# A change to a kernel

A Trainium2 kernel in raw Bass. Each change is traced through the code before it is run; then its result is given, and at the end why.

## The inputs

From the reference program:

~~~python
kernel_name = 'mk_perceiver_d2_seqx_r8_e2c65c'
~~~

The reference program's inputs, by name, type and shape:

~~~text
x: float32 [4, 128, 128]
ctx_1024: float32 [4, 2048, 128]
L0_xattn_Wq: float32 [128, 128]
L0_xattn_bq: float32 [128]
L0_xattn_Wk: float32 [128, 128]
L0_xattn_bk: float32 [128]
L0_xattn_Wv: float32 [128, 128]
L0_xattn_bv: float32 [128]
L0_xattn_Wo: float32 [128, 128]
L0_xattn_bo: float32 [128]
L0_attn_W_in: float32 [128, 512]
L0_attn_conv_w: float32 [256, 1, 4]
L0_attn_conv_b: float32 [256]
L0_attn_W_x: float32 [256, 40]
L0_attn_W_dt: float32 [8, 256]
L0_attn_b_dt: float32 [256]
L0_attn_A_log: float32 [256, 16]
L0_attn_D: float32 [256]
L0_attn_W_out: float32 [256, 128]
L0_ffn_w_gate: float32 [512, 128]
L0_ffn_w_up: float32 [512, 128]
L0_ffn_w_down: float32 [128, 512]
L1_xattn_Wg: float32 [128, 128]
L1_xattn_bg: float32 [128]
L1_xattn_Wo: float32 [128, 128]
L1_xattn_bo: float32 [128]
L1_attn_w_qkv: float32 [384, 128]
L1_attn_w_proj: float32 [128, 128]
L1_attn_b_proj: float32 [128]
L1_attn_rel_bias_table: float32 [32, 16]
L1_ffn_W1: float32 [512, 128]
L1_ffn_b1: float32 [512]
L1_ffn_W2: float32 [128, 512]
L1_ffn_b2: float32 [128]
~~~

## The kernel

This version passes the check below. Parts that the changes do not touch are left out, as marked.

~~~python
from contextlib import ExitStack
import concourse.bass as bass
from concourse import mybir
ALU = mybir.AluOpType
ACT = mybir.ActivationFunctionType
F32 = mybir.dt.float32
BF16 = mybir.dt.bfloat16
AX = mybir.AxisListType.X
P = 128
NB = 4
D = 128
T = NB * P
NH, HD = 16, 8
HG = 4
# ... lines 15 to 17 left out
DH = 2
NS = 16
DTR = 8
CONV = 4
INNER = 512
IC = INNER // P
# ... lines 24 to 31 left out
BC = 2 * NS
DBC = 3 * BC + DTR
EARLY = [("x", T), ("ident", P), ("wqT", D), ("wkT", D), ("wvT", D)]
COLS = [("bq", 1), ("bk", 1), ("bv", 1), ("head_mask", HG), ("conv_b", DH), ("b_dt", DH), ("d_skip", DH),
        ("a_log", DH * NS), ("b1", IC), ("bg", 1), ("one_hot", BC), ("woT", D), ("head_rows", D)]
LATE = [("w_in", 4 * P), ("w_x", DH * DBC), ("w_dt", DH * P), ("w_out", DH * D), ("w_gateT", INNER),
        ("w_upT", INNER), ("w_downT", INNER), ("w1T", INNER), ("w2T", INNER), ("wgT", D), ("wo1", D),
        ("wqkvT", 3 * D), ("w_projT", D), ("bias_table", NH), ("bias_hot", 2 * P)]
ROWS = ["bo0", "bo1", "b_proj", "b2"]
LAG = 2
RING = 5
INVERSE, INVERSE_T, VALUES, SCALE, PROJECT, ADD, RSTD, NORM, TURN = 6, 7, 8, 9, 10, 11, 11, 12, 13
def due(t, stage):
# ... lines 45 to 51 stand in the diff
FILLS = {"early_in": 20, "bc_parts": 16, "hidden": 12, "hidden_rest": 12, "swiglu_out": 4}
SSM_GROUPS = [(0, 2, [(1, 0), (1, 2 * P)], (0, 0)), (2, 3, [(2, 0), (2, P)], (2, 2 * P)),
              (3, 4, [(3, 0), (5, 0)], (4, 0))]
def places(fields):
    at, out = 0, {}
    for name, width in fields:
        out[name] = (at, at + width)
        at += width
    return out, at
def two_layers(nc, early, cols, late, rows, ctx_T, taps, ctx, out):
    st = ExitStack()
    with st:
        def sb(name, shape, dt=F32):
            return st.enter_context(nc.sbuf_tensor(name, shape, dt))
        def sem(name):
            return st.enter_context(nc.semaphore(name))
# ... lines 68 to 78 left out
        def L(name):
            return late_sb[:, la[name][0]:la[name][1]]
        def row(name):
            return rows_sb[:, ROWS.index(name), :]
        ident = E("ident")
# ... lines 84 to 87 left out
        bias_dram = nc.dram_tensor("bias_scratch", (NH, P * (REL + 2)), F32)
        X = [E("x").rearrange("p (b d) -> p b d", b=NB)]
        X += [sb(f"x{i}", [P, NB, D])[:, :, :] for i in range(1, 7)]
        xb = sb("xb", [P, NB, D])
# ... lines 92 to 96 left out
        xn_T = sb("xn_T", [P, T])
# ... lines 98 to 101 left out
        one_hot_b = sb("one_hot_b", [P, BC], BF16)
        v_T = sb("v_T", [P, P])
        k_T = sb("k_T", [P, T])
        v_heads = sb("v_heads", [P, NB, HG, NG, HG, HD])
        neg_max = sb("neg_max", [P, 4, HG])
        probs = sb("probs", [P, 4, HG, P])
# ... lines 108 to 114 left out
        def turn(branch, shape, dt=F32, at=None):
            size = 1
            for n in shape:
                size *= n
            words = size if dt == F32 else size // 2
            at = used.get(branch, 0) if at is None else at
            used[branch] = at + words
            assert used[branch] <= REGION, (branch, used[branch])
            flat = region[:, at:at + words]
            if dt != F32:
                flat = flat.bitcast(dt)
            if len(shape) == 1:
                return flat
            names = "abcdef"[:len(shape)]
            return flat.rearrange(f"p ({' '.join(names)}) -> p {' '.join(names)}", **dict(zip(names, shape)))
        decay = turn("ssm", [NDA, T])
        wz = turn("heads", [2, HG, NG, HG, HD], at=used["ssm"])
        u = turn("ssm", [DH, T])
        gate = turn("ssm", [DH, T])
        bc_parts = sb("bc_parts", [3 * BC, T], BF16)
        delta = turn("ssm", [DH, T])
        du = turn("ssm", [DH, T])
        a_neg = sb("a_neg", [P, DH, NS])
        loop_at = used["ssm"]
        w_tap = turn("ssm", [CONV, DH * P])
        xn_pad = turn("ssm", [NB, CONV - 1 + P])
        used["ssm"] = loop_at + 4 * T
        sp = turn("ssm", [DH, 3, T])
# ... lines 143 to 155 stand in the diff
        w_tmp = sb("w_tmp", [P, INNER])
        q_heads = turn("heads", [HG, T], at=8960)
        probs_T = turn("heads", [2 * NG, HG, P])
        w_names = ["w_gateT", "w_upT", "w_downT", "w1T", "w2T"]
        wq = [sb(f"wq_{n}", [P, INNER], BF16) for n in w_names]
        w_pair = sb("w_pair", [2, 1])
        w_diag = sb("w_diag", [2, 2])
        q_abs = sb("q_abs", [P, NB])
        q_step = sb("q_step", [P, NB])
        q_inv = sb("q_inv", [P, NB])
        q_mul = sb("q_mul", [P, NB])
        q_gate = sb("q_gate", [P, NB])
        q_up = sb("q_up", [P, NB])
        q_rnd = turn("swiglu", [NB, D])
        xq = sb("xq", [P, NB, D], BF16)
        xq_T = sb("xq_T", [P, T], BF16)
        sw = turn("swiglu", [NB, INNER])
        hid = turn("swiglu", [NB, INNER])
# ... lines 174 to 178 left out
        h_rnd = turn("swiglu", [NB, INNER])
        hq = turn("swiglu", [NB, INNER], BF16)
        hq_T = turn("swiglu", [NB, IC, P], BF16)
        neg_biased = turn("self", [3, HG, P])
# ... lines 183 to 190 left out
        p2 = turn("gated", [2, 4, 512])
        p2_T = turn("gated", [4, 4, P])
        mix_T = turn("gated", [2, P])
        g_T = turn("gated", [T])
        rel_bias = turn("gated", [NH, P])
        ext = sb("ext", [P, 2, 2, IC])
        ext_row = sb("ext_row", [2 * IC, 2])
        ident_255 = sb("ident_255", [2 * IC, 2 * IC])
        neg_round = sb("neg_round", [P, 1])
        rng = sb("rng", [P, 2, 2])
        zs = sb("zs", [P, 2, 8])
        t1 = turn("mlp", [T])
        t2 = turn("mlp", [T])
        h_T = turn("mlp", [IC, T])
        h_r1 = turn("mlp", [IC, T])
        h_r2 = turn("mlp", [IC, T])
# ... lines 207 to 217 stand in the diff
            return bank[b - 2][:, 0:P]
        def sums_bank(v):
            return bank[2 if v == 2 * NB - 1 else 7]
        def turned_xn(n, b):
            at = bank[[7 - b % 2 * 4, 6 if b else 7, 5 + b % 2, 7 if b == 3 else b][n]]
            return at[:, 3 * P:4 * P] if n == 1 else at[:, b * P:b * P + P]
        def turned_xq(b):
            return bank[0 if b % 2 else 7][:, 0:P // 2].bitcast(BF16)
        def kv_bank(v, i):
            return bank[4 if v == 0 and i == 1 else 6]
        def v_tok_at(v):
            return bank[6 if v else 4][:, 2 * P:3 * P]
        names = """taps_in early_in cols_in late_in rows_in bias_out bias_in stored consts ones_set eps_set act_step dve_step
# ... lines 231 to 237 stand in the diff
        S = {n: sem("s_" + n) for n in names}
# ... lines 239 to 244 stand in the diff
        @block.sync
        def _(sp_):
            sp_.dma_start(early_sb[:, :], early).then_inc(S["early_in"], 16)
            for half, here in ((slice(0, NC // 2), ctx_T_in[0]), (slice(NC // 2, NC), ctx_T_rest_in)):
                sp_.dma_start(ctx_T_sb[:, 0, half, :], ctx_T[0][:, half, :]).then_inc(here, 16)
            sp_.dma_start(cols_sb[:, :], cols).then_inc(S["cols_in"], 16)
            for b in range(1, NB):
                sp_.dma_start(ctx_T_sb[:, b, :, :], ctx_T[b]).then_inc(ctx_T_in[b], 16)
            sp_.dma_start(rows_sb[:, :, :].rearrange("p r d -> p (r d)"),
                          rows.partition_broadcast(P)).then_inc(S["rows_in"], 16)
            sp_.dma_start(late_sb[:, :], late).then_inc(S["late_in"], 16)
# ... lines 256 to 261 stand in the diff
            sp_.dma_start(skewed, bias_vec[:, None, 0:REL].to_broadcast([NH, P, REL])).then_inc(S["bias_out"], 16)
            sp_.wait_ge(S["bias_out"], 16)
            sp_.wait_ge(S["x_ready"], 3 * NB)
            by_query = bass.AP(bias_dram, P - 1, [[REL + 1, P], [P * (REL + 2), NH], [1, P]])
            sp_.dma_start(rel_bias[:, :, :], by_query).then_inc(S["bias_in"], 16)
            for b in (0, 2):
                sp_.wait_ge(S["x_ready"], 5 * NB + b + 1)
                sp_.dma_start(out[b], X[6][:, b, :]).then_inc(S["stored"], 16)
            sp_.wait_ge(S["stored"], 16 * NB)
        @block.gpsimd
        def _(pool):
# ... lines 273 to 279 left out
            done(pool.memset(v_heads[:, :, :, :, :, :].rearrange("p b j g k d -> p (b j g k d)"), 0.0), "pads")
            done(pool.memset(xn_pad[:, :, 0:CONV - 1], 0.0), "pads")
            done(pool.memset(decay[:, :, 0:T:P], 0.0), "pads")
            pool.wait_ge(S["early_in"], 16)
            for i, name in enumerate(("wkT", "wvT")):
# ... lines 285 to 287 left out
            def add_bias(i, name):
# ... lines 289 to 293 left out
                done(pool.tensor_tensor(xb[:, :, :], X[i], row(name)[:, None, :].to_broadcast([P, NB, D]), ALU.add),
# ... lines 295 to 298 left out
            for j in range(CONV):
                done(pool.tensor_tensor(w_tap[:, j, :], L("w_in")[:, 0:DH * P], w_tap[:, j, :], ALU.mult), "w_tap")
            pool.wait_ge(S["w_scaled"], 1)
            def quantise_weight(i):
# ... lines 303 to 305 left out
                link(pool.tensor_scalar(w_tmp[:, :], L(w_names[i]), w_inv[:, i:i + 1], ROUND, ALU.mult, ALU.add))
                link(pool.tensor_scalar(w_tmp[:, :], w_tmp[:, :], ROUND + top_q, ROUND - top_q, ALU.min, ALU.max))
                done(pool.tensor_scalar(wq[i][:, :], w_tmp[:, :], -ROUND, 1.0, ALU.add, ALU.mult), "w_quant")
            for i in range(3):
                quantise_weight(i)
            pool.wait_ge(S["dt_base"], 1)
            pool.wait_ge(S["sp_exp"], DH)
            done(pool.tensor_tensor(delta[:, 1, :], du[:, 1, :], sp[:, 1, 1, :], ALU.add), "delta_rest")
            pool.wait_ge(S["delta_rest"], 1)
            pool.wait_ge(S["u"], DH * len(SSM_GROUPS))
            done(pool.tensor_tensor(du[:, 1, :], delta[:, 1, :], u[:, 1, :], ALU.mult), "du_rest")
# ... lines 317 to 326 stand in the diff
            add_bias(4, "b_proj")
            add_bias(5, "b2")
        @block.scalar
        def _(act):
            steps = [0]
            def link(ins):
                done(ins, "act_step")
                steps[0] += 1
                act.wait_ge(S["act_step"], steps[0])
            def rsqrt_var(i, b):
                act.wait_ge(S["ln_mv"], NB * i + b + 1)
                link(act.activation(lnv[:, b:b + 1], mv[:, b, 1:2], ACT.Ln, bias=eps_col[:, :]))
                done(act.activation(rstd[:, b:b + 1], lnv[:, b:b + 1], ACT.Exp, scale=-0.5), "ln_rstd")
            def copy_xn_T(n, b):
                act.wait_ge(S["xnT"], NB * n + b + 1)
                dst = xn_pad[:, b, CONV - 1:] if n == 1 else xn_T[:, b * P:b * P + P]
                if n == 1:
                    act.wait_ge(S["pads"], 2)
                done(act.activation(dst, turned_xn(n, b), ACT.Copy), "xnT_sb")
            def keys(v):
                act.wait_ge(S["kv_ps"], 2 * v + 2 if v else 1)
                done(act.activation(k_T[:, v * P:v * P + P], bank[6][:, 0:P], ACT.Identity, bias=C("bk")), "k_sb")
# ... lines 349 to 367 left out
            def heads_out(v):
# ... lines 369 to 371 left out
                done(act.activation(o_T[:, :], bank[5][:, 0:P], ACT.Copy), "o_sb")
            def self_keys(b):
                act.wait_ge(S["kv_ps"], 2 * NB + 1 + b // (NB - 1))
                done(act.activation(k_T[:, b * P:b * P + P], bank[6][:, b * P:b * P + P], ACT.Copy), "k_sb")
            def attention(ph):
                for t in range(STEPS[ph]):
                    if ph == 0 and t % NG == 3 and t // NG + 1 < NB:
                        keys(t // NG + 1)
                    if t < 4 * NB:
# ... lines 381 to 388 left out
                        for j in range(HG):
                            h = HG * g + j
                            ins = act.activation(probs[:, w % 4, j, :], src[:, j, :], ACT.Exp,
                                                 bias=neg_max[:, w % 4, j:j + 1], scale=1.0 if ph == 0 else -1.0,
                                                 accum_out=row_sum[:, v % 2, h:h + 1])
                        done(ins, "probs")
# ... lines 395 to 406 left out
                    if ph == 1 and t in (1, 4, LAST_QK + 1):
                        self_keys((1, 4, LAST_QK + 1).index(t) + 1)
# ... lines 409 to 423 left out
            done(act.activation(one_hot_b[:, :], C("one_hot", 0, BC), ACT.Copy), "consts")
            done(act.activation(ident_b[:, :], ident, ACT.Copy), "consts")
            done(act.activation(ident_255[:, :], ident[0:2 * IC, 0:2 * IC], ACT.Copy, scale=INV255), "consts")
            a_rates = a_neg[:, :, :].rearrange("p a n -> p (a n)")
            link(act.activation(a_rates, C("a_log", 0, DH * NS), ACT.Exp))
            done(act.activation(a_rates, a_rates, ACT.Copy, scale=-1.0), "a_neg")
            attention(0)
            channel_inputs(0)
            channel_inputs(1)
            gates(0)
            gates(1)
            channel_inputs(2)
            gates(2)
            for hf in range(DH):
                done(act.activation(skip[:, hf, :], ident, ACT.Copy, scale=C("d_skip", hf)), "skip")
            act.wait_ge(S["dbc_ps"], 1)
            done(act.activation(dt_low[96:96 + DTR, :], bank[6][96:96 + DTR, :], ACT.Copy), "dt_sb")
            done(act.activation(bc_parts[:, :], bank[6][0:3 * BC, :], ACT.Copy), "bc_hi")
            act.preload_act_table_set("natural_log_exp_and_others")
            for hf in range(DH):
                act.wait_ge(S["dt_ps"], hf + 1)
                done(act.activation(sp[:, hf, 0, :], bank[4 + hf][:, :], ACT.Abs, bias=C("b_dt", hf)), "sp_abs")
            for hf in range(DH):
# ... lines 447 to 477 stand in the diff
                    act.wait_ge(S["state"], k - NDA + 1)
                dst = decay[:, k % NDA, :].rearrange("p (b t) -> p b t", b=NB)[:, :, 1:]
# ... lines 480 to 493 stand in the diff
            for b in range(NB):
                act.wait_ge(S["q_mul"], b // 2 + 1)
                done(act.activation(q_rnd[:, b, :], xn[:, b, :], ACT.Identity, scale=q_mul[:, b:b + 1],
                                    bias=round_col[:, :]), "q_rnd")
            def copy_xq_T(b):
                act.wait_ge(S["xqT"], b + 1)
                done(act.activation(xq_T[:, b * P:b * P + P], turned_xq(b), ACT.Copy), "xqT_sb")
            def silu(b):
                act.wait_ge(S["q_gate"], 1)
                act.wait_ge(S["gate_ps"], b + 1)
                done(act.activation(sw[:, b, :], bank[1 + b % 2][:, :], ACT.Silu, scale=q_gate[:, b:b + 1]), "silu")
# ... lines 505 to 508 left out
            def copy_hq_T(b):
                act.wait_ge(S["hqT"], b + 1)
                done(act.activation(hq_T[:, b].rearrange("p c t -> p (c t)"),
                                    bank[5 + b % 2][:, 0:256].bitcast(BF16), ACT.Copy), "hqT_sb")
# ... lines 513 to 529 left out
            def copy_g(b):
                act.wait_ge(S["g_ps"], b + 1)
                done(act.activation(g_T[:, b * P:b * P + P], bank[4 + b % 2][:, b * P:b * P + P], ACT.Copy),
# ... lines 533 to 545 left out
            def copy_mix(b):
# ... lines 547 to 549 left out
                done(act.activation(mix_T[:, b % 2, :], bank[6][:, (b % 2) * P:(b % 2) * P + P], ACT.Copy), "mix_sb")
# ... lines 551 to 572 left out
            for b in (2, 3):
                act.wait_ge(S["xn"], 5 * NB + b + 1)
                done(act.activation(X[5][:, b, :], late_proj(b), ACT.Copy), "x_ready")
# ... lines 576 to 586 left out
            for b in (1, 3):
                act.wait_ge(S["x_ready"], 5 * NB + b + 1)
                act.dma_start(out[b], X[6][:, b, :]).then_inc(S["stored"], 16)
        @block.vector
        def _(dve):
# ... lines 592 to 602 left out
            def moments(i, b):
                if i:
                    dve.wait_ge(S["x_ready"], NB * (i - 1) + b + 1)
                link(dve.bn_stats(stats[:, b, :], X[i][:, b, :]))
                done(dve.bn_aggr(mv[:, b, :], stats[:, b, :]), "ln_mv")
            def normed(i, b):
                dve.wait_ge(S["ln_rstd"], NB * i + b + 1)
                done(dve.tensor_scalar(xn[:, b, :], X[i][:, b, :], mv[:, b, 0:1], rstd[:, b:b + 1],
                                       ALU.subtract, ALU.mult), "xn")
            def place_values(b, src):
                own = bass.AP(v_heads, b * HG * NG * HG * HD,
# ... lines 614 to 618 left out
            def reduce_weight(i):
                dve.wait_ge(S["late_in"], 16)
                done(dve.tensor_reduce(w_red[:, i:i + 1], L(w_names[i]), AX, ALU.add if i < 3 else ALU.max,
                                       apply_absolute_value=True), "w_red")
            def weight_sums():
# ... lines 624 to 626 left out
                link(dve.tensor_scalar(w_scale[:, 0:3], bank[6][:, 0:3], 1.0 / (INNER * D), 1e-5, ALU.mult, ALU.max))
                done(dve.tensor_scalar(w_diag[:, :], ident[0:2, 0:2], w_pair[:, 0:1], None, ALU.mult), "w_diag")
            def weight_inverses():
                dve.wait_ge(S["w_all"], 1)
                link(dve.tensor_scalar(w_scale[:, 3:5], bank[6][:, 8:10], INV127, 1e-8, ALU.mult, ALU.max))
                done(dve.reciprocal(w_inv[:, :], w_scale[:, :]), "w_scaled")
            def queries(ph, b):
# ... lines 634 to 636 left out
                q = bank[5][:, None, cols].to_broadcast([P, HG, P])
                mask = C("head_mask", 0, HG)[:, :, None].to_broadcast([P, HG, P])
                if ph == 0:
                    ins = dve.scalar_tensor_tensor(q_heads[:, :, cols], q, C("bq"), mask, ALU.add, ALU.mult)
                else:
                    ins = dve.tensor_tensor(q_heads[:, :, cols], q, mask, ALU.mult)
# ... lines 643 to 649 left out
            def scaled(v):
# ... lines 651 to 654 left out
                done(dve.tensor_tensor(attn_T[:, v % 2, :], o_T[:, :], sums_bank(v)[:, P:2 * P], ALU.mult), "attn")
            def inverse(v):
                dve.wait_ge(S["probs"], 4 * v + 4)
# ... lines 658 to 669 left out
            def attention(ph):
                i_out = 1 if ph == 0 else 5
                for t in range(STEPS[ph]):
                    if t < 4 * NB:
                        w = ph * 16 + t
                        b, g = t // NG, t % NG
                        if ph == 0 and t == 3:
                            dve.wait_ge(S["pads"], 1)
# ... lines 678 to 680 left out
                        if ph == 0:
                            if w >= 4:
                                dve.wait_ge(S["probs"], w - 3)
                            done(dve.tensor_reduce(neg_max[:, w % 4, :], src, AX, ALU.max, negate=True), "neg_max")
                        else:
                            dve.wait_ge(S["bias_in"], 16)
                            dve.wait_ge(S["probs"], w - 2)
# ... lines 688 to 693 left out
                    if t in query_steps:
                        queries(ph, query_steps.index(t) + 1)
# ... lines 696 to 704 left out
                    if due(t, ADD) is not None:
# ... lines 706 to 709 left out
                        done(dve.tensor_tensor(X[i_out][:, b, :], bank[5][:, 2 * P:3 * P], xb[:, b, :], ALU.add),
# ... lines 711 to 739 left out
            def affine_bounds(i, w):
                z = zs[:, i, :]
                at = mark(dve.tensor_scalar(z[:, 7:8], rng[:, i, 1:2], z[:, 1:2], 255.0, ALU.mult, ALU.mult))
                done(dve.tensor_tensor(z[:, 5:6], z[:, 0:1], w_scale[:, w:w + 1], ALU.mult), "z_out")
                after(at)
                link(dve.tensor_scalar(z[:, 2:3], z[:, 7:8], ROUND, ROUND, ALU.add, ALU.max))
                link(dve.tensor_scalar(z[:, 6:7], z[:, 2:3], ROUND + 255.0, -1.0, ALU.min, ALU.mult))
                mark(dve.tensor_scalar(z[:, 3:4], z[:, 6:7], 2.0 * ROUND, None, ALU.add))
                link(dve.tensor_scalar(z[:, 4:5], z[:, 6:7], 2.0 * ROUND, 255.0, ALU.add, ALU.add))
            done(dve.memset(eps_col[:, :], EPS), "eps_set")
            link(dve.memset(round_col[:, :], ROUND))
            link(dve.memset(neg_round[:, :], -ROUND))
            dve.wait_ge(S["early_in"], 16)
            moments(0, 0)
            moments(0, 1)
            normed(0, 0)
            moments(0, 2)
            normed(0, 1)
            moments(0, 3)
            queries(0, 0)
# ... lines 760 to 765 stand in the diff
                done(dve.tensor_copy(bc_parts[0:end, :], bc_rest[0:end, :]), "bc_parts")
                dve.wait_ge(S["bc_parts"], 1 if end > BC else 2)
            for hf in range(DH):
                dve.wait_ge(S["sp_abs"], hf + 1)
                ins = dve.tensor_scalar(du[:, hf, :], bank[4 + hf][:, :], C("b_dt", hf), 0.0, ALU.add, ALU.max)
            done(ins, "dt_base")
            dve.wait_ge(S["dt_base"], 1)
            dve.wait_ge(S["sp_exp"], 1)
            done(dve.tensor_tensor(delta[:, 0, :], du[:, 0, :], sp[:, 0, 1, :], ALU.add), "delta")
            dve.wait_ge(S["delta"], 1)
            dve.wait_ge(S["u"], DH * (len(SSM_GROUPS) - 1) + 1)
# ... lines 777 to 787 stand in the diff
            for k in range(NS * DH):
                if k == 1:
                    drive(2)
                    dve.wait_ge(S["du_rest"], 1)
                    drive(1)
                if k >= 2 and k + 1 < NS * DH and (k + 1) // DH not in BY_PE:
                    drive(k + 1)
                if k // DH in BY_PE:
                    dve.wait_ge(S["drive_pe"], DH * BY_PE.index(k // DH) + k % DH + 1)
                else:
                    dve.wait_ge(S["drive"], 3 if k == 1 else drives_before(k) + 1)
                dve.wait_ge(S["decay"], k + 1)
                if k >= 3:
                    dve.wait_ge(S["read"], k - 2)
                done(dve.tensor_tensor_scan(state[:, k % 3, :], decay[:, k % NDA, :], bank[3 + k % 3][:, :], 0.0,
# ... lines 803 to 811 stand in the diff
                dve.wait_ge(S["y"], DH * (NS - 1) + hf + 1)
                done(dve.tensor_tensor(y2[:, hf, :], bank[6 + hf][:, :], gate[:, hf, :], ALU.mult), "y2")
            for b in range(NB):
                dve.wait_ge(S["out_ps"], b + 1)
                done(dve.tensor_tensor(X[2][:, b, :], bank[b][:, 0:P], X[1][:, b, :], ALU.add), "x_ready")
                moments(2, b)
            def token_steps(src, size, step, inv, mul, pair, ready, between=()):
                cols = slice(2 * pair, 2 * pair + 2)
                between = list(between) + [None] * 3
                at = mark(dve.tensor_reduce(size[:, cols], src[:, cols, :], AX, ALU.max, apply_absolute_value=True))
                if between[0]:
# ... lines 823 to 832 left out
                done(dve.tensor_scalar(mul[:, cols], inv[:, cols], 127.0, None, ALU.mult), ready)
# ... lines 834 to 841 left out
            done(dve.tensor_scalar(q_gate[:, :], q_step[:, :], w_scale[:, 0:1], INV127, ALU.mult, ALU.mult), "q_gate")
            link(dve.tensor_scalar(q_up[:, :], q_step[:, :], w_scale[:, 1:2], INV127, ALU.mult, ALU.mult))
# ... lines 844 to 846 left out
            def hidden(b):
                dve.wait_ge(S["silu"], b + 1)
                dve.wait_ge(S["up_ps"], b + 1)
                done(dve.scalar_tensor_tensor(hid[:, b, :], bank[3 + b % 2][:, :], q_up[:, b:b + 1], sw[:, b, :],
                                              ALU.mult, ALU.mult), "hid")
# ... lines 852 to 861 left out
            link(dve.tensor_scalar(h_out[:, :], h_step[:, :], w_scale[:, 2:3], INV127, ALU.mult, ALU.mult))
            rounded(2)
            rounded(3)
            for b in range(NB):
                dve.wait_ge(S["down"], b + 1)
                done(dve.scalar_tensor_tensor(X[3][:, b, :], bank[7 if b % 2 else 0][:, 0:D], h_out[:, b:b + 1],
                                              X[2][:, b, :], ALU.mult, ALU.add), "x_ready")
# ... lines 869 to 880 left out
            def finish_gated(b):
# ... lines 882 to 886 left out
                done(dve.scalar_tensor_tensor(X[4][:, b, :], bank[7][:, 128 + (b % 2) * P:256 + (b % 2) * P],
                                              inv[:, b:b + 1], xb[:, b, :], ALU.mult, ALU.add), "x_ready")
# ... lines 889 to 919 left out
            def late_normed(b):
                dve.wait_ge(S["ln_rstd"], 5 * NB + b + 1)
                done(dve.tensor_scalar(xn[:, b, :], late_proj(b), mv[:, b, 0:1], rstd[:, b:b + 1],
                                       ALU.subtract, ALU.mult), "xn")
# ... lines 924 to 940 left out
            rounded_at = mark(dve.tensor_scalar(t1, bank[6][:, :], zs[:, 0, 1:2], ROUND, ALU.mult, ALU.add))
# ... lines 942 to 952 left out
            last = IC - 1
            rounded_at = mark(dve.tensor_scalar(h_r1[:, last, :], h_T[:, last, :], zs[:, 1, 1:2], ROUND,
                                                ALU.mult, ALU.add))
            affine_bounds(1, 4)
            def clip(c):
                if c == last:
# ... lines 959 to 962 left out
                return done(ins, "h_clip") if c == last else mark(ins)
# ... lines 964 to 966 left out
            clip(last)
# ... lines 968 to 974 left out
            for b in range(NB):
                dve.wait_ge(S["down8"], b + 1)
                done(dve.scalar_tensor_tensor(X[6][:, b, :], bank[3 + b][:, 0:D], zs[:, 1, 5:6], xb[:, b, :],
                                              ALU.mult, ALU.add), "x_ready")
        @block.tensor
        def _(pe):
            def mm(dst, lhsT, rhs, start=True, stop=True):
                return pe.matmul(dst, lhsT, rhs, start=start, stop=stop)
            def turn_xn(i, n, b):
# ... lines 984 to 986 left out
                elif n == 1:
# ... lines 988 to 992 left out
                elif b >= 2:
# ... lines 994 to 996 left out
                done(pe.transpose(turned_xn(n, b), xn[:, b, :], ident), "xnT")
            def keep_warm(n, at):
                for _ in range(n):
                    mm(bank[at][:, 0:2 * P], ones[:, :].bitcast(BF16)[:, 0:P], ones[:, :].bitcast(BF16))
            def keys_values(v, i):
                if v >= 2:
                    pe.wait_ge(S["v_sb"], v)
                elif v == 1:
                    pe.wait_ge(S["k_sb"], 1)
                for j in range(HG):
                    pe.wait_ge(ctx_T_rest_in if v == 0 and j >= HG // 2 else ctx_T_in[v], 16)
                    for g in range(NG):
                        ins = mm(kv_bank(v, i)[32 * g:32 * g + 32, i * P:i * P + P],
# ... lines 1010 to 1012 left out
            def turn_values(v):
                pe.wait_ge(S["k_sb"], v + 1)
                pe.wait_ge(S["vT_sb"], v + 1)
                done(pe.transpose(v_tok_at(v), v_T[:, :], ident), "v_tok_ps")
            def weight_sums():
# ... lines 1018 to 1021 left out
                mm(bank[6][:, 0:3], ones[:, :], w_red[:, 0:3])
                pe.transpose(bank[6][0:2, P:2 * P], w_red[:, 3:5], ident)
                done(mm(bank[6][0:NH, 2 * P:4 * P], L("bias_table")[0:NBUCKET, :], L("bias_hot")[0:NBUCKET, :]), "bias_vec")
            def spread_maxima():
                pe.wait_ge(S["w_diag"], 1)
                done(mm(bank[6][:, 8:10], ones[0:2, :], w_diag[:, :]), "w_all")
            def channels(i, part):
# ... lines 1029 to 1031 left out
                if part == "gates":
                    for hf in range(DH):
                        ins = mm(bank[gate_bank][:, at + hf * n:at + hf * n + n],
                                 L("w_in")[:, (DH + hf) * P:(DH + hf + 1) * P], xn_pad[:, b0:b1, CONV - 1:])
# ... lines 1036 to 1039 left out
                for j in range(CONV):
                    ins = mm(bank[conv_bank][:, col:col + n], w_tap[:, j, part * P:part * P + P],
                             xn_pad[:, b0:b1, j:j + P], j == 0, j == CONV - 1)
                done(ins, "conv_ps")
            def self_queries_keys(b0, b1):
# ... lines 1045 to 1049 left out
                done(mm(bank[5][:, cols], L("wqkvT")[:, 0:D], xn_T[:, cols]), "q_ps")
                done(mm(bank[6][:, cols], L("wqkvT")[:, D:2 * D], xn_T[:, cols]), "kv_ps")
            def self_values():
                pe.wait_ge(S["xnT_sb"], 4 * NB)
                for b in range(NB):
                    ins = mm(bank[7][:, b * P:b * P + P], xn_T[:, b * P:b * P + P], L("wqkvT")[:, 2 * D:3 * D])
                done(ins, "v_ps")
            def turn_probs(w):
                pe.wait_ge(S["probs"], w + 1)
                for j in range(HG):
                    ins = pe.transpose(step_bank(w)[:, j * P:j * P + P], probs[:, w % 4, j, :], ident)
                done(ins, "probs_T_ps")
            def turn_inverse(ph, b):
# ... lines 1063 to 1067 left out
                elif b >= 1:
                    pe.wait_ge(S["attn"], v)
                elif ph == 1:
# ... lines 1071 to 1073 left out
                done(pe.transpose(sums_bank(v)[0:NH, 0:P], inv_sum[:, v % 2, :], ident), "invT_ps")
            def heads(ph, b):
# ... lines 1076 to 1081 left out
                elif b >= 1:
                    pe.wait_ge(S["x_ready"], (0 if ph == 0 else 4 * NB) + b)
                for j in range(HG):
                    for g in range(NG):
                        ins = mm(bank[5][32 * g:32 * g + 32, 0:P],
# ... lines 1087 to 1089 left out
            def spread_inverse(ph, b):
                v = ph * NB + b
                pe.wait_ge(S["invT_sb"], v + 1)
                done(mm(sums_bank(v)[:, P:2 * P], C("head_rows", 0, D)[0:NH, :], inv_T[:, :]), "spread_ps")
            def scores(ph, t):
# ... lines 1095 to 1102 left out
                for j in range(HG):
                    for i in range(2):
                        rows = slice(32 * (g0 + i), 32 * (g0 + i) + 32)
                        ins = mm(step_bank(t + i)[:, j * P:j * P + P], q_heads[rows, j, cols], k_T[rows, cols])
                        if j == HG - 1:
                            done(ins, "scores")
            def attention(ph):
                w_o = C("woT", 0, D) if ph == 0 else L("w_projT")
                for t in range(STEPS[ph]):
# ... lines 1112 to 1118 left out
                    if ph == 0 and t == 1:
                        pe.wait_ge(S["xnT_sb"], NB)
                        done(mm(bank[5][:, P:T], E("wqT"), xn_T[:, P:T]), "q_ps")
# ... lines 1122 to 1145 left out
                    if due(t, PROJECT) is not None:
                        v = ph * NB + due(t, PROJECT)
                        pe.wait_ge(S["attn"], v + 1)
                        done(mm(bank[5][:, 2 * P:3 * P], attn_T[:, v % 2, :], w_o), "proj")
# ... lines 1150 to 1160 left out
            done(mm(bank[5][:, 0:P], E("wqT"), xn_T[:, 0:P]), "q_ps")
# ... lines 1162 to 1165 left out
            for i, (b0, b1, _, _) in enumerate(SSM_GROUPS):
                cols = slice(b0 * P, b1 * P)
                for hf in range(DH):
                    pe.wait_ge(S["u"], DH * i + hf + 1)
                    ins = mm(bank[6][0:DBC, cols], L("w_x")[:, hf * DBC:(hf + 1) * DBC], u[:, hf, cols],
                             hf == 0, hf == DH - 1)
            done(ins, "dbc_ps")
            pe.wait_ge(S["dt_sb"], 1)
            for hf in range(DH):
                done(mm(bank[4 + hf][:, :], L("w_dt")[96:96 + DTR, hf * P:hf * P + P], dt_low[96:96 + DTR, :]), "dt_ps")
            keep_warm(FILLS["bc_parts"], 7)
# ... lines 1177 to 1208 stand in the diff
            def drive(k):
                n, hf = k // DH, k % DH
# ... lines 1211 to 1236 stand in the diff
                    pe.wait_ge(S["read_last"], 1)
                else:
                    pe.wait_ge(S["read"], k + 1)
                done(mm(bank[6 + hf][:, :], ident, read[:, k % 3, :], False, n == NS - 1), "y")
            for hf in range(DH):
                pe.wait_ge(S["y2"], hf + 1)
                for b in range(NB):
                    ins = mm(bank[b][:, 0:P], y2[:, hf, b * P:b * P + P],
                             L("w_out")[:, hf * D:hf * D + D], hf == 0, hf == DH - 1)
                    if hf == DH - 1:
                        done(ins, "out_ps")
# ... lines 1248 to 1252 left out
            def gate_up(b):
# ... lines 1254 to 1257 left out
                done(mm(bank[1 + b % 2][:, :], xq_T[:, b * P:b * P + P], wq[0][:, :]), "gate_ps")
                if b >= 2:
                    pe.wait_ge(S["hid"], b - 1)
                done(mm(bank[3 + b % 2][:, :], xq_T[:, b * P:b * P + P], wq[1][:, :]), "up_ps")
# ... lines 1262 to 1269 left out
            def down(b):
# ... lines 1271 to 1274 left out
                for c in range(IC):
                    ins = mm(bank[7 if b % 2 else 0][:, 0:D], hq_T[:, b, c, :], wq[2][:, c * P:c * P + P],
# ... lines 1277 to 1297 left out
            def gated_queries(b):
# ... lines 1299 to 1301 left out
                done(mm(bank[4 + b % 2][:, b * P:b * P + P], L("wgT"), xn_T[:, b * P:b * P + P]), "g_ps")
            def gated_scores(b, g):
                if b >= 1:
                    pe.wait_ge(S["p2"], 4 * (b - 1) + g + 1)
                done(mm(bank[g][:, :], g_T[:, b * P:b * P + P],
                        ctx_T_sb[:, b, 4 * g:4 * g + 4, :].rearrange("p c k -> p (c k)")), "g_scores")
            def mix(b, g):
# ... lines 1309 to 1313 left out
                for c in range(4):
                    ins = mm(bank[6][:, (b % 2) * P:(b % 2) * P + P], ctx_sb[:, b, HG * c + g, :], p2_T[:, w % 4, c, :],
                             g == 0 and c == 0, g == 3 and c == 3)
                done(ins, "mix")
            def project_mix(b):
# ... lines 1319 to 1323 left out
                done(mm(bank[7][:, 128 + (b % 2) * P:256 + (b % 2) * P], mix_T[:, b % 2, :], L("wo1")), "fin")
# ... lines 1325 to 1334 left out
            for b in range(NB):
                ins = mm(bank[7][:, b:b + 1], xn_T[:, b * P:b * P + P], C("bg"))
# ... lines 1337 to 1340 left out
            for b in range(NB):
                for g in range(4):
# ... lines 1343 to 1346 left out
                    for c in range(4):
                        ins = pe.transpose(bank[4 + w % 2][:, c * P:c * P + P], p2[:, b % 2, g, c * P:c * P + P], ident)
# ... lines 1349 to 1362 left out
            def late_project(b):
# ... lines 1364 to 1366 left out
                mm(late_proj(b), ident, xb[:, b, :], True, False)
                pe.wait_ge(S["attn"], v + 1)
                done(mm(late_proj(b), attn_T[:, v % 2, :], L("w_projT"), False, True), "proj")
            def turn_last_xn(b):
                pe.wait_ge(S["xn"], 5 * NB + b + 1)
                ins = pe.transpose(bank[6][:, b * P:b * P + P], xn[:, b, :], ident)
                if b == NB - 1:
                    done(ins, "xnT_all")
            def extremes(i):
                pe.wait_ge(S["ext"], NB + i)
                done(pe.transpose(bank[7][0:2 * IC, 384:512], ext[:, i, :, :].rearrange("p m c -> p (m c)"), ident),
                     "ext_ps")
                pe.wait_ge(S["ext_row"], i + 1)
                done(mm(bank[7][:, 256:256 + 2 * IC], ext_row[:, i:i + 1].to_broadcast([2 * IC, P]), ident_255[:, :]),
# ... lines 1381 to 1397 left out
            for c in range(IC):
                done(mm(bank[c][:, :], wq[3][:, c * P:c * P + P], xq_T[:, :]), "hid_ps")
            extremes(1)
            for i, c in enumerate((0, 1, IC - 1, 2)):
# ... lines 1402 to 1405 left out
                for b in range(NB):
                    ins = mm(bank[3 + b][:, 0:D], h_q[:, c, b * P:b * P + P], wq[4][:, c * P:c * P + P],
# ... lines 1408 to 1422 left out
def packed(inputs):
# ... lines 1424 to 1431 left out
    def col(v):
        return v.reshape(-1, P).T
    head_mask = np.zeros((P, HG), np.float32)
    one_hot = np.zeros((P, BC), np.float32)
    for p in range(P):
        head_mask[p, p // HD % HG] = HD ** -0.5
        if p < 3 * BC:
            one_hot[p, p % BC] = 1.0
# ... lines 1440 to 1442 left out
    w_x = a["L0_attn_W_x"]
    w_x = np.concatenate([w_x[:, DTR:]] * 3 + [w_x[:, :DTR]], 1)
    early = {"x": a["x"].transpose(1, 0, 2).reshape(P, T), "ident": np.eye(P, dtype=np.float32),
             "wqT": a["L0_xattn_Wq"].T, "wkT": a["L0_xattn_Wk"].T, "wvT": a["L0_xattn_Wv"].T}
    cols = {"bq": col(a["L0_xattn_bq"]), "bk": col(a["L0_xattn_bk"]), "bv": col(a["L0_xattn_bv"]), "head_mask": head_mask,
# ... lines 1448 to 1450 left out
            "woT": a["L0_xattn_Wo"].T, "head_rows": head_rows}
    late = {"w_in": a["L0_attn_W_in"], "w_x": by_chunk(w_x), "w_dt": rows_of(a["L0_attn_W_dt"], 96),
            "w_out": by_chunk(a["L0_attn_W_out"]), "w_gateT": a["L0_ffn_w_gate"].T, "w_upT": a["L0_ffn_w_up"].T,
            "w_downT": by_chunk(a["L0_ffn_w_down"].T), "w1T": a["L1_ffn_W1"].T, "w2T": by_chunk(a["L1_ffn_W2"].T),
            "wgT": a["L1_xattn_Wg"].T, "wo1": a["L1_xattn_Wo"], "wqkvT": a["L1_attn_w_qkv"].T,
            "w_projT": a["L1_attn_w_proj"].T, "bias_table": rows_of(a["L1_attn_rel_bias_table"]), "bias_hot": buckets()}
    rows = [a[n] for n in ("L0_xattn_bo", "L1_xattn_bo", "L1_attn_b_proj", "L1_ffn_b2")]
    context = a["ctx_1024"]
    return {
# ... lines 1460 to 1464 left out
        "taps": np.ascontiguousarray(a["L0_attn_conv_w"].reshape(DH * P, CONV).T.reshape(-1)),
        "ctx": np.ascontiguousarray(context),
    }
def kernel(**inputs):
# ... lines 1469 to 1472 left out
    args = [nc.dram_tensor(n, a.shape, mybir.dt.from_np(a.dtype), kind="ExternalInput").ap() for n, a in arrays.items()]
    out = nc.dram_tensor("out", (NB, P, D), F32, kind="ExternalOutput").ap()
# ... lines 1475 to 1477 left out
~~~

## The check

Each version is built for the chip and then run in the instruction-level simulator with its race detector on. The run must end, and the outputs must be finite and agree with the reference within bounds. A version can fail by a data race, a semaphore race, a deadlock, NaN or inf, wrong values, a read of memory that it has not written, or a refusal by the build. The simulator fills memory that was never written with NaN and refuses most reads of bytes that still belong to an earlier tile.

## Change 1, to the kernel above

~~~diff
--- before.py
+++ after.py
@@ -45,7 +45,9 @@
     b = (t - stage) // NG
     return b if (t - stage) % NG == 0 and 0 <= b < NB else None
 STEPS = NG * (NB - 1) + TURN + 1, 4 * NB
-BY_PE = tuple(range(5, NS, 2))
+BY_PE = (4, 5, 7, 8, 9, 11, 12, 13, 15)
+BY_B = tuple(n for n in range(NS) if n not in BY_PE)
+C_GROUPS = [(0, 1), (1, 2), (2, 5), (5, 8), (8, 12), (12, NS)]
 WEIGHTS = 9
 LAST_TURN, LAST_QK = 2, 6
 CHANNELS = {17: [(0, 0)], 18: [(0, 1)], 23: [(0, "gates"), (1, "gates")], 25: [(1, 0), (1, 1)]}
@@ -143,13 +145,16 @@
         bc_rest = turn("ssm", [T])
         dt_low = turn("ssm", [T])
         state = turn("ssm", [3, T], at=loop_at)
-        c_sb = turn("ssm", [2, T])
         read = turn("ssm", [3, T])
         skip = turn("skip", [DH, P], at=loop_at + 12 * T)
         y2 = turn("ssm", [DH, T])
         du_T = turn("ssm", [NB, DH, P])
-        du_B = turn("ssm", [NB, DH, P])
+        du_B = turn("ssm", [2, NB, DH, P])
+        c_region = turn("ssm", [3, T])
         b_tok = sb("b_tok", [P, NB, NS])
+        bc_f32 = sb("bc_f32", [BC, T])
+        c_own = sb("c_own", [P, 2, T])
+        c_dram = nc.dram_tensor("c_scratch", (NS, T), F32)
         w_red = sb("w_red", [P, 5])
         w_scale = sb("w_scale", [P, 5])
         w_inv = sb("w_inv", [P, 5])
@@ -207,11 +212,24 @@
         h_q = turn("mlp", [IC, T], BF16)
         bank = [st.enter_context(nc.psum_tensor(f"bank{i}", [P, 512], F32)) for i in range(8)]
         def spread_bank(n):
-            return 1 if n == 1 else 0
+            return BY_B.index(n) % 2 * 2
+        def c_rows(n):
+            if n < 2:
+                return c_own[:, n, :]
+            if n < 5:
+                return c_region[:, n - 2, :]
+            if n < 8:
+                return (xn_T[:, :], k_T[:, :], xb[:, :, :].rearrange("p b d -> p (b d)"))[n - 5]
+            if n < 12:
+                return probs[:, n - 8].rearrange("p h k -> p (h k)")
+            return X[n - 9].rearrange("p b d -> p (b d)")
+        def c_full(n):
+            n0, n1 = C_GROUPS[c_group(n)]
+            return 16 * (n1 - n0)
+        def c_group(n):
+            return next(i for i, (n0, n1) in enumerate(C_GROUPS) if n0 <= n < n1)
         def drives_before(k):
             return k - DH * sum(n < k // DH for n in BY_PE)
-        def spreads_before(n):
-            return n - sum(m < n for m in BY_PE)
         def step_bank(w):
             return bank[w % (4 * NB) % RING]
         def late_proj(b):
@@ -231,7 +249,7 @@
             pool_step w_red w_diag w_all w_scaled w_quant bias_vec bias_sb ln_mv ln_rstd xn xnT xnT_sb x_ready
             xb_ready q_ps q_heads wz kv_ps k_sb vT_sb v_tok_ps v_ps v_sb scores neg_max probs probs_T_ps
             probs_T_sb pv inv_sum invT_ps invT_sb spread_ps o_sb attn proj gates_ps conv_ps w_tap u gate_sb dbc_ps
-            bc_hi bc_parts dt_sb dt_ps sp_abs sp_exp dt_base delta delta_rest du du_rest read_last skip a_neg pads b_ps c_ps c_sb
+            bc_hi bc_parts dt_sb dt_ps sp_abs sp_exp dt_base delta delta_rest du du_rest read_last skip a_neg pads b_ps bc_f32 c_out
             decay drive drive_pe b_tok_ps b_tok duT duT_sb du_B state read y y2 out_ps q_mul q_rnd h_mul h_rnd xq q_gate xqT xqT_sb gate_ps up_ps silu
             hid hq hqT hqT_sb down g_ps g_sb g_scores c_gate_ps c_gate row_max shift p2 p2T p2T_sb mix mix_sb
             fin ext ext_ps ext_row rng z_inv z_out xnT_all xq8 hid_ps hid_sb h_round h_clip h_q h_q_last down8""".split()
@@ -239,6 +257,7 @@
         ctx_T_in = [sem(f"s_ctx_T_in{b}") for b in range(NB)]
         ctx_T_rest_in = sem("s_ctx_T_rest_in")
         ctx_in = [sem(f"s_ctx_in{b}") for b in range(NB)]
+        c_in = [sem(f"s_c_in{i}") for i in range(len(C_GROUPS))]
         def done(ins, name):
             return ins.then_inc(S[name], 1)
         block = st.enter_context(nc.Block())
@@ -256,6 +275,11 @@
             sp_.dma_start(w_tap[:, :, :].rearrange("p j c -> p (j c)"), taps.partition_broadcast(P)).then_inc(S["taps_in"], 16)
             for b in range(NB):
                 sp_.dma_start(ctx_sb[:, b, :, :], ctx[b].rearrange("(p r) d -> p r d", r=NC)).then_inc(ctx_in[b], 16)
+            sp_.wait_ge(S["bc_f32"], 1)
+            sp_.dma_start(c_dram.ap(), bc_f32[NS:BC, :]).then_inc(S["c_out"], 16)
+            sp_.wait_ge(S["c_out"], 16)
+            for n in range(NS):
+                sp_.dma_start(c_rows(n), bass.AP(c_dram, n * T, [[0, P], [1, T]])).then_inc(c_in[c_group(n)], 16)
             sp_.wait_ge(S["bias_sb"], 1)
             sp_.wait_ge(S["state"], 2)
             skewed = bass.AP(bias_dram, 0, [[P * (REL + 2), NH], [REL + 2, P], [1, REL]])
@@ -317,10 +341,10 @@
             for k in range(NS * DH - 1):
                 n = k // DH
                 pool.wait_ge(S["state"], k + 1)
-                pool.wait_ge(S["c_sb"], n + 1)
+                pool.wait_ge(c_in[c_group(n)], c_full(n))
                 if k >= 3:
                     pool.wait_ge(S["y"], k - 2)
-                done(pool.tensor_tensor(read[:, k % 3, :], state[:, k % 3, :], c_sb[:, n % 2, :], ALU.mult), "read")
+                done(pool.tensor_tensor(read[:, k % 3, :], state[:, k % 3, :], c_rows(n), ALU.mult), "read")
             for i in (3, 4):
                 quantise_weight(i)
             add_bias(3, "bo1")
@@ -447,31 +471,24 @@
                 act.wait_ge(S["sp_abs"], hf + 1)
                 link(act.activation(sp[:, hf, 2, :], sp[:, hf, 0, :], ACT.Exp, scale=-1.0))
                 done(act.activation(sp[:, hf, 1, :], sp[:, hf, 2, :], ACT.Ln, bias=1.0), "sp_exp")
-            def copy_c(n):
-                act.wait_ge(S["c_ps"], n + 1)
-                if n >= 2:
-                    act.wait_ge(S["read"], DH * (n - 1))
-                done(act.activation(c_sb[:, n % 2, :], bank[2][:, :], ACT.Copy), "c_sb")
             def copy_du_T(hf):
                 act.wait_ge(S["duT"], hf + 1)
                 done(act.activation(du_T[:, :, hf, :], bank[1][:, :].rearrange("p (b c) -> p b c", b=NB), ACT.Copy),
                      "duT_sb")
             def scale_du(n):
                 i = BY_PE.index(n)
-                if i:
-                    act.wait_ge(S["drive_pe"], DH * i)
-                else:
+                if i >= 2:
+                    act.wait_ge(S["drive_pe"], DH * (i - 1))
+                elif i == 0:
                     act.wait_ge(S["b_tok"], 1)
                     act.wait_ge(S["duT_sb"], DH)
                 for b in range(NB):
-                    ins = act.activation(du_B[:, b].rearrange("p h c -> p (h c)"), du_T[:, b].rearrange("p h c -> p (h c)"),
+                    ins = act.activation(du_B[:, i % 2, b].rearrange("p h c -> p (h c)"), du_T[:, b].rearrange("p h c -> p (h c)"),
                                          ACT.Copy, scale=b_tok[:, b, n:n + 1])
                 done(ins, "du_B")
             act.wait_ge(S["a_neg"], 1)
             for k in range(NS * DH):
                 n, hf = k // DH, k % DH
-                if hf == 0 and n:
-                    copy_c(n)
                 if n == 0:
                     act.wait_ge(S["delta_rest" if hf else "delta"], 1)
                 if k >= NDA:
@@ -480,14 +497,13 @@
                 src = delta[:, hf, :].rearrange("p (b t) -> p b t", b=NB)[:, :, 1:]
                 done(act.activation(dst, src, ACT.Exp, scale=a_neg[:, hf, n:n + 1]), "decay")
                 if k == 0:
-                    copy_c(0)
                     act.wait_ge(S["b_tok_ps"], 1)
-                    done(act.activation(b_tok[:, :, :].rearrange("p b n -> p (b n)"), bank[5][:, 0:NB * NS], ACT.Copy),
-                         "b_tok")
-                if k in (5, 6):
-                    copy_du_T(k - 5)
-                if hf == DH - 1 and n + 1 in BY_PE:
-                    scale_du(n + 1)
+                    done(act.activation(b_tok[:, :, :], bank[1][:, 0:P].rearrange("p (b n) -> p b n", b=NB)[:, :, 0:NS],
+                                        ACT.Copy), "b_tok")
+                if k in (2, 4):
+                    copy_du_T(k // 2 - 1)
+                if hf == DH - 1 and n + 2 in BY_PE:
+                    scale_du(n + 2)
             for b in range(NB):
                 rsqrt_var(2, b)
             act.preload_act_table_set("silu_and_others")
@@ -760,6 +776,8 @@
             normed(0, 2)
             normed(0, 3)
             attention(0)
+            dve.wait_ge(S["dbc_ps"], 1)
+            done(dve.tensor_copy(bc_f32[:, :], bank[6][0:BC, :]), "bc_f32")
             dve.wait_ge(S["bc_hi"], 1)
             for rest, end in ((bank[6], 2 * BC), (bc_rest, BC)):
                 link(dve.tensor_tensor(bc_rest[0:end, :], rest[0:end, :], bc_parts[0:end, :], ALU.subtract))
@@ -777,11 +795,9 @@
             done(dve.tensor_tensor(du[:, 0, :], delta[:, 0, :], u[:, 0, :], ALU.mult), "du")
             def drive(k):
                 n, hf = k // DH, k % DH
-                dve.wait_ge(S["b_ps"], spreads_before(n) + 1)
+                dve.wait_ge(S["b_ps"], BY_B.index(n) + 1)
                 if k >= 3:
                     dve.wait_ge(S["state"], k - 2)
-                if k == 2:
-                    dve.wait_ge(S["b_tok"], 1)
                 done(dve.tensor_tensor(bank[3 + k % 3][:, :], du[:, hf, :], bank[spread_bank(n)][:, :], ALU.mult), "drive")
             dve.wait_ge(S["du"], 1)
             drive(0)
@@ -803,9 +819,9 @@
                                             ALU.mult, ALU.add), "state")
             last = NS * DH - 1
             dve.wait_ge(S["state"], last + 1)
-            dve.wait_ge(S["c_sb"], NS)
+            dve.wait_ge(c_in[c_group(NS - 1)], c_full(NS - 1))
             dve.wait_ge(S["y"], last - 2)
-            done(dve.tensor_tensor(read[:, last % 3, :], state[:, last % 3, :], c_sb[:, (NS - 1) % 2, :], ALU.mult),
+            done(dve.tensor_tensor(read[:, last % 3, :], state[:, last % 3, :], c_rows(NS - 1), ALU.mult),
                  "read_last")
             dve.wait_ge(S["gate_sb"], len(SSM_GROUPS))
             for hf in range(DH):
@@ -1177,32 +1193,25 @@
             pe.wait_ge(S["bc_parts"], 2)
             pe.wait_ge(S["consts"], 2)
             def spread_b(n):
-                if n == 2:
-                    pe.wait_ge(S["drive"], DH + 1)
-                elif n > 2:
-                    pe.wait_ge(S["drive"], drives_before(DH * n))
+                i = BY_B.index(n)
+                if i >= 2:
+                    pe.wait_ge(S["drive"], DH * (i - 1))
                 else:
                     pe.wait_ge(S["gate_sb"], len(SSM_GROUPS))
-                if n not in BY_PE:
-                    done(mm(bank[spread_bank(n)][:, :], one_hot_b[0:3 * BC, n:n + 1].to_broadcast([3 * BC, P]),
-                            bc_parts[:, :]), "b_ps")
-            def spread_c(n):
-                if n >= 1:
-                    pe.wait_ge(S["c_sb"], n)
-                done(mm(bank[2][:, :], one_hot_b[0:3 * BC, NS + n:NS + n + 1].to_broadcast([3 * BC, P]),
-                        bc_parts[:, :]), "c_ps")
+                done(mm(bank[spread_bank(n)][:, :], one_hot_b[0:3 * BC, n:n + 1].to_broadcast([3 * BC, P]),
+                        bc_parts[:, :]), "b_ps")
             def tokens_of_b():
-                pe.wait_ge(S["dt_base"], 1)
+                pe.wait_ge(S["bc_f32"], 1)
                 for b in range(NB):
-                    for hf in range(DH):
-                        ins = mm(bank[5][:, b * NS:b * NS + NS], u[:, hf, b * P:b * P + P],
-                                 L("w_x")[:, hf * DBC:hf * DBC + NS], hf == 0, hf == DH - 1)
+                    ins = pe.transpose(bank[1][:, b * BC:b * BC + BC], bc_f32[:, b * P:b * P + P], ident[0:BC, 0:BC])
                 done(ins, "b_tok_ps")
             def turn_du(hf):
                 if hf:
                     pe.wait_ge(S["duT_sb"], hf)
+                    pe.wait_ge(S["du_rest"], 1)
                 else:
-                    pe.wait_ge(S["drive"], 2 * DH)
+                    pe.wait_ge(S["du"], 1)
+                    pe.wait_ge(S["b_tok"], 1)
                 for b in range(NB):
                     ins = pe.transpose(bank[1][:, b * P:b * P + P], du[:, hf, b * P:b * P + P], ident)
                 done(ins, "duT")
@@ -1211,26 +1220,20 @@
                 pe.wait_ge(S["du_B"], BY_PE.index(n) + 1)
                 pe.wait_ge(S["state"], k - 2)
                 for b in range(NB):
-                    ins = pe.transpose(bank[3 + k % 3][:, b * P:b * P + P], du_B[:, b, hf, :], ident)
+                    ins = pe.transpose(bank[3 + k % 3][:, b * P:b * P + P], du_B[:, BY_PE.index(n) % 2, b, hf, :], ident)
                 done(ins, "drive_pe")
             spread_b(0)
-            spread_c(0)
             spread_b(1)
             tokens_of_b()
-            spread_c(1)
             pe.wait_ge(S["skip"], DH)
             for hf in range(DH):
                 mm(bank[6 + hf][:, :], skip[:, hf, :], u[:, hf, :], True, False)
             for k in range(NS * DH):
                 n, hf = k // DH, k % DH
-                if k in (2, 4):
-                    turn_du(k // 2 - 1)
-                if hf == 0 and n + 2 < NS and n != 1:
+                if k in (1, 2):
+                    turn_du(k - 1)
+                if hf == 0 and n + 2 in BY_B:
                     spread_b(n + 2)
-                    spread_c(n + 2)
-                elif k == 3:
-                    spread_b(3)
-                    spread_c(3)
                 if (k + 3) // DH in BY_PE:
                     drive(k + 3)
                 if k == NS * DH - 1:
~~~

### Trace

1. The diff, in order.
   - Constants: `BY_PE` becomes (4,5,7,8,9,11,12,13,15). `BY_B` and `C_GROUPS` are new.
   - Buffers: `c_sb` goes. `du_B` gets two slots. `c_region`, `bc_f32`, `c_own` and DRAM `c_dram` arrive.
   - Helpers: `spread_bank` alternates banks 0 and 2. `c_rows`, `c_full` and `c_group` are new, and `spreads_before` goes.
   - Semaphores: `bc_f32`, `c_out` and six `c_in` replace `c_ps` and `c_sb`.
   - Sync: stores C rows to DRAM, then broadcasts 16 rows back.
   - Pool: reads `c_rows(n)`.
   - ScalarE: `copy_c` goes, `scale_du` runs two n ahead, `b_tok` comes from bank 1, `copy_du_T` runs at k = 2 and 4.
   - VectorE: copies bank 6 to `bc_f32`. `drive` loses its `b_tok` wait. The last read uses `c_rows(15)`.
   - TensorE: `spread_b` has new waits, `spread_c` goes, `tokens_of_b` transposes into bank 1, `turn_du` runs at k = 1 and 2.

2. Region layout, in units of T from `loop_at`: `state` 0-3, `read` 3-6, `y2` 6-8, `du_T` 8-10, `du_B` 10-14, `c_region` 14-17. The top grows by 3T. `REGION` is in an unprinted line, so the total cannot be compared with it. Older tenants include `sp` 4-10, `bc_rest` 10-11, `dt_low` 11-12 and `skip` 12-12.5.
   - Does the first `du_B` write (slot 0, n = 4) hit live `bc_rest` or `dt_low`? It waits for `duT_sb` 2. That follows `du_rest`, and both old readers are earlier: VectorE finished `bc_rest` before `dt_base`, and TensorE read `dt_low` before `dt_ps`.
   - Slot 1 covers `skip`. Its TensorE reads precede `turn_du(0)`, and matmuls complete in program order, so `duT` covers them.

3. C values. `w_x` is three copies of [B, C], then dt, so bank 6 partitions 16-31 are C. `bc_f32[NS:BC, :]` is 16 rows of 512, which matches `c_dram`. Sync waits for `c_out` 16 before the broadcast reads, so the DRAM write has landed. The groups count 16, 16, 48, 48, 64 and 64, and every reader waits for its group's full count; an intermediate value is never used.

4. Targets of those DMAs: `c_own`, `c_region`, `xn_T`, `k_T`, `xb`, four slots of `probs`, and `X[3]` to `X[6]`. Sync starts after `bc_f32` 1, which follows VectorE's `attention(0)` and `dbc_ps`. `dbc_ps` comes after TensorE's phase-0 readers of `xn_T`, `k_T` and `probs`. `X[1]` and `X[2]` are untouched. Later writers come after the state loop. No failure shows here.

5. The added VectorE copy: `dve.wait_ge(S["dbc_ps"], 1)` then `tensor_copy(bc_f32[:, :], bank[6][0:BC, :])`. On ScalarE, `act.wait_ge(S["dbc_ps"], 1)` precedes a read of `bank[6][96:...]` and then of `bank[6][0:3 * BC, :]` into `bc_parts`. Does anything order the two engines? The next VectorE wait, `bc_hi`, stands after the copy, and ScalarE waits for nothing from VectorE. Both read bank 6 in quadrant 0. The Trainium skill's PSUM page says that ScalarE and VectorE reads of one bank and quadrant at the same time collide too. The printed code elsewhere separates such reads: `sp_abs` is awaited before VectorE reads bank 4 + hf. This is an open bank conflict, at least a possible one.

6. `tokens_of_b` waits for `bc_f32` 1. Four transposes of [32,128] with a 32x32 identity fill 128 columns of bank 1. `b_tok` takes the first 16 of each 32, which are the B columns. Earlier gate and conv readers of the banks are covered by `gate_sb` in `spread_b(0)`. `turn_du(0)` waits for `b_tok` before overwriting bank 1, and `turn_du(1)` waits for `duT_sb` 1 and `du_rest`. These close.

7. `scale_du`: i = 0 is n = 4, slot 0; i = 1 is n = 5, slot 1, with no wait but behind i = 0's waits on the same queue. i = 2 is n = 7, slot 0, and waits for `drive_pe` 2, the two drives of n = 4. The last, i = 8, is slot 0 and waits for 14, the drives of i = 0 to 6, which include i = 6 in slot 0. The counts fit.

8. `spread_b`. `BY_B` = (0, 1, 2, 3, 6, 10, 14). Banks: n = 0 in bank 0, n = 1 in bank 2, n = 2 in bank 0, n = 3 in bank 2, n = 6 in bank 0. For i ≥ 2 the wait is `S["drive"], DH * (i - 1)`. For n = 2 that is 2, intended to mean both drives of n = 0, k = 0 and k = 1, are done with bank 0.
   - Is that the order in which VectorE issues them? `drive(0)` stands before the loop. At k = 1 the code is `drive(2)`, `dve.wait_ge(S["du_rest"], 1)`, `drive(1)`. The increments are therefore: 1 from k = 0, 2 from k = 2, 3 from k = 1.
   - `drive(2)` reads bank 2. `drive(1)` reads `bank[spread_bank(0)]`, bank 0. At `drive` = 2, `drive(1)` has not completed, and may not have started.
   - The removed lines had `if n == 2: pe.wait_ge(S["drive"], DH + 1)`, which is 3. That exception is gone.

9. When does TensorE reach `spread_b(2)`? At k = 0, `hf == 0 and n + 2 in BY_B` holds. Before it stand `spread_b(0)`, `spread_b(1)`, `tokens_of_b`, the `skip` wait and two matmuls; none waits for `drive(1)`. `turn_du(1)`, with its `du_rest` wait, comes only at k = 2, and that wait concerns Pool, not `drive(1)`. So once `drive` reaches 2, the matmul overwrites all 512 columns of bank 0 with row B2, while `drive(1)` needs B0 there. VectorE waits for nothing of TensorE in between: its `b_ps` wait for n = 0 is 1, long met. The two accesses are unordered on every schedule.

10. Other `spread_b` trips: n = 3, i = 3, wait 4. The order is k = 0, 2, 1, 3, so 4 covers k = 2 and k = 3, the readers of bank 2. n = 6, i = 4, wait 6 covers k = 4 and 5 in bank 0. n = 14, i = 6, wait 10 covers n = 6 in bank 0. Only n = 2 fails. No cycle appears: `drive(2)` needs only `b_ps` 2, issued before.

11. Weighing. The missing edge between `spread_b(2)` and `drive(1)` on bank 0 holds on every schedule, a write against a read at the same bytes with no ordering. The bank 6 read pair in step 5 has the same kind of outcome and comes earlier, though it rests on read against read. Wrong drive values would only follow from the race. The forecast is a data race.

Verdict before the run: it fails with a data race (chance of passing: 4 in 100).

### Result

The version failed with a data race.

~~~text
PsumBankConflict: PSUM bank conflict (core 0): Activation READ(bank6) and the earlier DVE READ(bank6) both use PSUM bank 6, partitions 0-31, and nothing orders them: the earlier instruction is DVE instruction #95 and engine Activation is only synchronized with DVE instructions through #94.
Prior Instruction I-1166 : DVE TensorCopy wait:S[s_dbc_ps]>=1 out=[dt.float32@bc_f32_set:[[512, 32], [1, 512]]] in=[dt.float32@bank6_set:[[512, 32], [1, 512]]]  update:S[s_bc_f32]++1
Current Instruction I-496 : ACT Activation out=[dt.bfloat16@bc_parts_set:[[512, 96], [1, 512]]] in=[dt.float32@bank6_set:[[512, 96], [1, 512]], 0, 1, 0] func=ActivationFunctionType.Copy  update:S[s_bc_hi]++1
~~~

## Trying a fix

Step 5 found this fault: prior I-1166 is the VectorE copy into `bc_f32`, current I-496 the ScalarE copy into `bc_parts`, both reading bank 6, partitions 0-31; ScalarE is synchronized only through VectorE #94, not #95. Steps 8 and 9 add the bank 0 slip, also mended.

~~~diff
--- before.py
+++ after.py
@@ -777,7 +777,6 @@
             normed(0, 3)
             attention(0)
-            dve.wait_ge(S["dbc_ps"], 1)
+            dve.wait_ge(S["bc_hi"], 1)
             done(dve.tensor_copy(bc_f32[:, :], bank[6][0:BC, :]), "bc_f32")
-            dve.wait_ge(S["bc_hi"], 1)
             for rest, end in ((bank[6], 2 * BC), (bc_rest, BC)):
                 link(dve.tensor_tensor(bc_rest[0:end, :], rest[0:end, :], bc_parts[0:end, :], ALU.subtract))
@@ -1196,5 +1195,5 @@
                 i = BY_B.index(n)
                 if i >= 2:
-                    pe.wait_ge(S["drive"], DH * (i - 1))
+                    pe.wait_ge(S["drive"], max(DH * (i - 1), DH + 1))
                 else:
                     pe.wait_ge(S["gate_sb"], len(SSM_GROUPS))
~~~

`bc_hi` follows both ScalarE reads of bank 6 and implies `dbc_ps`, so the VectorE copy is ordered after them. The `drive` floor of 3 covers `drive(1)` before `spread_b(2)`; later waits stay 4, 6, 8 and 10. `drive(1)` needs Pool's `du_rest` and an already issued spread, so no cycle appears. The remaining risk is a fault behind these two, in the reused C buffers or left-out lines. Chance of passing: 82 in 100.

The patched version passed the check.

The run confirms that the patched version passes the simulator's check; it was not run on a chip. The patch cures the bank 6 conflict by ordering its two readers. It gives up the overlap of the `bc_f32` copy with ScalarE's copies, so the DRAM store waits for `bc_hi` too. The `max(DH * (i - 1), DH + 1)` hunk changes only n = 2, from 2 to 3; no run tested it alone.

## Why change 1 failed

The deciding rule is in the message and in the Trainium skill's PSUM page: two engines may not use one bank and quadrant at once, reads against reads included. Before the change, the `bc_hi` wait stood ahead of VectorE's first read of bank 6 in this phase, which ordered the readers.

A chip would be exposed too. The page reports ScalarE-read with VectorE-read raising `PSUM_COLLISION`, with mostly wrong data in the colliding reads. Whether these two copies overlap in time was not run. It is possible, since one semaphore releases both engines, though ScalarE makes its `dt_low` copy first.

The trace in hindsight. Step 5 decided it. Step 11 put the reported pair second, behind `spread_b(2)` against `drive(1)`; the checker met the bank 6 pair. Step 5's "at least a possible one" is settled: the checker rejects the missing order.

The second fault, in steps 8 and 9, recounts correctly. The patched version does not have it, since its wait for n = 2 is 3. That fault was never reported by a run.

The check of the region total in step 2 rested on an unprinted `REGION`; the program reached the checker, so the space assert held.

To carry over. When a change adds an engine's access to a PSUM bank, check that it is ordered with every other engine's access to the same bank and quadrant, reads against reads included; a wait on a shared producer does not order two readers with each other. When a hand-written wait exception is folded into a formula, recount it against the actual issue order of the increments.
